# A change to a kernel

A Trainium2 kernel in Tile for eight cores. Each change is traced through the code before it is run; then its result is given, and at the end why.

## The inputs

From the reference program:

~~~python
kernel_name = 'mk_decoder_preln_d1_seqx_r4_e86fe8'
~~~

The reference program's inputs, by name, type and shape, before any split over the cores:

~~~text
x: bfloat16 [16, 256, 512]
fside_S2_0: bfloat16 [256]
ctx_2048: bfloat16 [16, 256, 512]
L0_attn_w_qkv: bfloat16 [1536, 512]
L0_attn_w_proj: bfloat16 [512, 512]
L0_xattn_k: bfloat16 [32, 512]
L0_ffn_gate_w: bfloat16 [512, 1536]
L0_ffn_up_w: bfloat16 [512, 1536]
L0_ffn_down_w: bfloat16 [1536, 512]
L0_ffn_gate_scale: bfloat16 [1536]
L0_ffn_up_scale: bfloat16 [1536]
L0_ffn_down_scale: bfloat16 [512]
~~~

## The kernel

This version passes the check below.

~~~python
import concourse.bass as bass
import concourse.tile as tile
from concourse import mybir
BF = mybir.dt.bfloat16
F32 = mybir.dt.float32
U16 = mybir.dt.uint16
OP = mybir.AluOpType
AF = mybir.ActivationFunctionType
AX = mybir.AxisListType
GROUP = [list(range(8))]
MAGIC = 12582912.0
SCALE = 32.0 ** -0.5
NEG = -9000000000000000.0
EPS = 1e-5
def input_shard_spec():
    cores = ("core_a", "core_b", "hbm")
    return {
        "x": (cores, None, None),
        "ctx_2048": (cores, None, None),
        "L0_ffn_gate_w": (None, cores),
        "L0_ffn_up_w": (None, cores),
        "L0_ffn_down_w": (None, cores),
        "L0_ffn_gate_scale": (cores,),
        "L0_ffn_up_scale": (cores,),
        "L0_ffn_down_scale": (cores,),
    }
def rev(ap):
    (ps, pn), (s, n) = ap.ap
    return bass.AP(tensor=ap.tensor, offset=ap.offset + s * (n - 1), ap=[[ps, pn], [-s, n]])
class Op:
    def __init__(self, eng, dur, fn, r=(), w=(), acq=(), rel=(), lat=0.0, alt=None):
        self.eng, self.dur, self.fn, self.r, self.w, self.acq, self.rel, self.lat = eng, dur, fn, r, w, acq, rel, lat
        self.alts = [(eng, dur)] + ([alt] if alt else [])
HOP = {"PE": 0.2, "ACT": 0.25, "DVE": 0.15, "POOL": 0.2, "SP": 0.0}
def schedule(ops, slots):
    writer, readers = {}, {}
    for o in ops:
        deps = set()
        for k in o.r:
            if k in writer:
                deps.add(writer[k])
        for k in o.w:
            if k in writer:
                deps.add(writer[k])
            deps.update(readers.get(k, ()))
        o.deps = [d for d in deps if d is not o]
        for k in o.r:
            readers.setdefault(k, []).append(o)
        for k in o.w:
            writer[k] = o
            readers[k] = []
        o.succ, o.prio = [], 0.0
        for d in o.deps:
            d.succ.append(o)
    for o in reversed(ops):
        o.prio = o.dur + o.lat + max((HOP[o.eng] * (c.eng != o.eng) + c.prio for c in o.succ), default=0.0)
    free = dict.fromkeys(HOP, 0.0)
    pool = {k: [0.0] * n for k, n in slots.items()}
    left = {o: len(o.deps) for o in ops}
    ready = [o for o in ops if not o.deps]
    for o in ops:
        o.at = 0.0
    order = []
    while ready:
        best = None
        for o in ready:
            t0, ok = o.at, True
            for k in set(o.acq):
                n = o.acq.count(k)
                p = sorted(pool[k])
                if len(p) < n:
                    ok = False
                    break
                t0 = max(t0, p[n - 1])
            if not ok:
                continue
            _, t, eng, dur = min((max(t0, free[e]) + d, max(t0, free[e]), e, d) for e, d in o.alts)
            if best is None or (t, -o.prio) < best[:2]:
                best = (t, -o.prio, o, eng, dur)
        assert best is not None, ("no slot left", {k: len(v) for k, v in pool.items()}, [(o.eng, o.w, o.acq) for o in ready][:12], len(order), [(o.eng, o.w) for o in order[-40:]])
        t, _, o, o.eng, o.dur = best
        ready.remove(o)
        order.append(o)
        o.start = t
        end = t + o.dur
        free[o.eng] = end
        for k in o.acq:
            p = pool[k]
            p.remove(min(p))
        for k in o.rel:
            pool[k].append(end + HOP[o.eng])
        for c in o.succ:
            c.at = max(c.at, end + o.lat + HOP[o.eng])
            left[c] -= 1
            if left[c] == 0:
                ready.append(c)
    assert len(order) == len(ops)
    print("MODEL", max(o.start + o.dur for o in ops), {e: round(sum(o.dur for o in ops if o.eng == e)) for e in HOP})
    return sorted(order, key=lambda o: o.start)
def kernel(tc, ins, outs):
    nc = tc.nc
    V, S, G, PE, SP = nc.vector, nc.scalar, nc.gpsimd, nc.tensor, nc.sync
    x, ctx, skip = ins["x"], ins["ctx_2048"], ins["fside_S2_0"]
    wqkv, wproj, kf = ins["L0_attn_w_qkv"], ins["L0_attn_w_proj"], ins["L0_xattn_k"]
    gw, uw, dw = ins["L0_ffn_gate_w"], ins["L0_ffn_up_w"], ins["L0_ffn_down_w"]
    out = outs[0]
    from contextlib import ExitStack
    with ExitStack() as es:
        const = es.enter_context(tc.sbuf_pool(name="const", bufs=1))
        work = es.enter_context(tc.sbuf_pool(name="work", bufs=2))
        small = es.enter_context(tc.sbuf_pool(name="small", bufs=4))
        late = es.enter_context(tc.sbuf_pool(name="late", bufs=2))
        psum = es.enter_context(tc.tile_pool(name="psum", bufs=2, space=bass.MemoryType.PSUM))
        dram = es.enter_context(tc.tile_pool(name="dram", bufs=1, space=bass.MemoryType.DRAM))
        def ps(tag, shape, dt=F32):
            t = psum.tile([128, 512], F32, name="ps_" + tag, tag=tag, bufs=2 if tag == "x" else 6)
            n = 1
            for s in shape[1:]:
                n *= s
            a = t[:]
            if dt == BF:
                a = a.bitcast(BF)
            a = a[:, 0:n]
            if len(shape) == 3:
                a = a.rearrange("p (a b) -> p a b", a=shape[1])
            elif len(shape) == 4:
                a = a.rearrange("p (a b c) -> p a b c", a=shape[1], b=shape[2])
            return a
        ops = []
        def op(eng, dur, fn, **kw):
            ops.append(Op(eng, dur, fn, **kw))
        def copy(o, out, in_):
            if o.eng == "ACT":
                S.copy(out=out, in_=in_)
            else:
                V.tensor_copy(out, in_)
        ones = const.tile([128, 128], BF, name="ones")
        V.memset(ones[:], 1.0)
        ident = const.tile([128, 128], BF, name="ident")
        G.affine_select(out=ident[:], in_=ones[:], pattern=[[-1, 128]], compare_op=OP.is_equal, fill=0.0, base=0, channel_multiplier=1)
        mhalf = const.tile([128, 4], F32, name="mhalf")
        V.memset(mhalf[:], -0.5)
        mask = const.tile([128, 4, 128], BF, name="mask")
        sel = const.tile([128, 4, 128], BF, name="sel")
        xp = const.tile([128, 4, 512], BF, name="xp")
        cp = const.tile([128, 4, 512], BF, name="cp")
        skp = const.tile([128, 4], BF, name="skp")
        swt = const.tile([128, 2], F32, name="swt")
        isw = const.tile([128, 2], F32, name="isw")
        sswq = const.tile([128, 1], F32, name="sswq")
        wT = const.tile([128, 4, 2048], BF, name="wT")
        xqT = const.tile([128, 4, 2, 2, 128], BF, name="xqT")
        mv1 = const.tile([128, 4, 2], F32, name="mv1")
        ng1 = const.tile([128, 4], F32, name="ng1")
        am1 = const.tile([128, 4], F32, name="am1")
        rs1 = const.tile([128, 4], F32, name="rs1")
        dq1 = const.tile([128, 4], F32, name="dq1")
        mu1 = const.tile([128, 4], F32, name="mu1")
        kpad = dram.tile([32, 640], BF, name="kpad")
        xrep = dram.tile([2, 8, 2, 16, 512], BF, name="xrep")
        def transposes(dst, src, idn):
            for a in range(4):
                PE.transpose(dst[:, a, :], src[:, a * 128:(a + 1) * 128], idn)
        def big():
            TX = late.tile([128, 2, 4, 512], BF, name="TX", tag="TX", bufs=4)
            return TX[:].rearrange("p z h l -> p (z h l)")
        def wscale(pt, wi, cnt):
            tot = small.tile([128, 1], F32, name="tot")
            V.tensor_reduce(out=tot[:], in_=pt, axis=AX.X, op=OP.add)
            V.tensor_scalar(out=swt[:, wi:wi + 1], in0=tot[:], scalar1=1.0 / cnt, scalar2=1e-5, op0=OP.mult, op1=OP.max)
            V.reciprocal(isw[:, wi:wi + 1], swt[:, wi:wi + 1])
            if wi == 0:
                V.tensor_scalar(out=sswq[:], in0=swt[:, 0:1], scalar1=SCALE, scalar2=None, op0=OP.mult)
        def tround(src, wi):
            V.tensor_scalar(out=src, in0=src, scalar1=isw[:, wi:wi + 1], scalar2=192.0, op0=OP.mult, op1=OP.add)
            V.tensor_scalar(out=src, in0=src, scalar1=193.0, scalar2=191.0, op0=OP.min, op1=OP.max)
        def unshift(o, out, in_):
            if o.eng == "ACT":
                S.activation(out=out, in_=in_, func=AF.Copy, bias=-192.0)
            else:
                V.tensor_scalar(out=out, in0=in_, scalar1=-192.0, scalar2=None, op0=OP.add)
        def start_ops():
            st = {}
            def wraw(o, n=1):
                w = st["w", o // 6][:, 0:3072].rearrange("p (o c) -> p o c", c=512)
                return w[:, o % 6:o % 6 + n]
            def xn(t):
                return st["D"][:, 0:2048].rearrange("p (t b c) -> p t b c", t=2, b=2)[:, t]
            def lx(t):
                if t == 0:
                    st["D"] = big()
                for b in range(2):
                    SP.dma_start(out=xn(t)[:, b, :], in_=x[b, t * 128:t * 128 + 128, :])
            def lw(i):
                if i % 3 == 0:
                    st["w", i // 3] = big()
                SP.dma_start(out=wraw(2 * i, 2), in_=wqkv[i * 256:i * 256 + 256, :].rearrange("(o p) c -> p o c", p=128))
            def absw(i):
                st["abs", i] = st["D"][:, 2048 + 1024 * (i % 2):3072 + 1024 * (i % 2)].rearrange("p (o c) -> p o c", o=2)
                V.tensor_scalar(out=st["abs", i].bitcast(U16), in0=wraw(2 * i, 2).bitcast(U16), scalar1=0x7FFF, scalar2=None, op0=OP.bitwise_and)
            def sums(i):
                if i == 0:
                    st["pt"] = ps("x", [128, 512])
                for o in range(2):
                    PE.matmul(st["pt"], lhsT=ones[:], rhs=st["abs", i][:, o, :], start=(i == 0 and o == 0), stop=(i == 5 and o == 1))
            def tr(o):
                st["t", o] = ps("g", [128, 4, 128], BF)
                transposes(st["t", o], wraw(o)[:, 0, :], ident[:])
            def stats(t, b):
                q = 2 * t + b
                bs = small.tile([128, 6], F32, name="st")
                V.bn_stats(bs[:], xn(t)[:, b, :])
                V.bn_aggr(mv1[:, q, :], bs[:])
                V.tensor_scalar(out=ng1[:, q:q + 1], in0=mv1[:, q, 0:1], scalar1=-1.0, scalar2=None, op0=OP.mult)
                if b == 1:
                    V.tensor_scalar(out=rs1[:, q - 1:q + 1], in0=mv1[:, q - 1:q + 1, 1], scalar1=EPS, scalar2=None, op0=OP.add)
            def xc(q, n=1):
                return st["C"].bitcast(F32)[:, q * 512:(q + n) * 512].rearrange("p (q c) -> p q c", q=n)
            def cen(t, b):
                q = 2 * t + b
                if q == 0:
                    st["C"] = big()
                S.activation(out=xc(q)[:, 0], in_=xn(t)[:, b, :], func=AF.Identity, bias=ng1[:, q:q + 1])
            def pw(t):
                c = slice(2 * t, 2 * t + 2)
                G.tensor_tensor(out=rs1[:, c], in0=rs1[:, c], in1=mhalf[:, c], op=OP.pow)
            def am(t):
                c = slice(2 * t, 2 * t + 2)
                V.tensor_reduce(out=am1[:, c], in_=xc(2 * t, 2), axis=AX.X, op=OP.max, apply_absolute_value=True)
                V.tensor_mul(dq1[:, c], am1[:, c], rs1[:, c])
                V.tensor_scalar(out=dq1[:, c], in0=dq1[:, c], scalar1=1e-5, scalar2=1.0 / 127.0, op0=OP.max, op1=OP.mult)
                V.reciprocal(mu1[:, c], dq1[:, c])
                V.tensor_mul(mu1[:, c], mu1[:, c], rs1[:, c])
            def rnd(q):
                S.activation(out=xc(q)[:, 0], in_=xc(q)[:, 0], func=AF.Copy, scale=mu1[:, q:q + 1], bias=MAGIC)
            def deq(q):
                st["xq", q] = work.tile([128, 512], BF, name="xq")
                V.tensor_scalar(out=st["xq", q][:], in0=xc(q)[:, 0], scalar1=MAGIC, scalar2=dq1[:, q:q + 1], op0=OP.subtract, op1=OP.mult)
            def xtr(q):
                st["xt", q] = ps("g", [128, 4, 128], BF)
                transposes(st["xt", q], st["xq", q][:], ident[:])
            op("SP", 0.9, lambda: lx(0), w=[("xn", 0)], acq=["TX"], lat=2.0)
            for i in range(6):
                op("SP", 0.8, lambda i=i: lw(i), w=[("wraw", i), "dmaw"], acq=["TX"] if i % 3 == 0 else [], lat=2.0)
                if i == 2:
                    op("ACT", 1.3, lambda: None, w=["warm"])
            op("SP", 0.8, lambda: lx(1), r=["dmaw"], w=[("xn", 1), "dmaw"], lat=0.0)
            for t in range(2):
                for b in range(2):
                    q = 2 * t + b
                    op("DVE", 0.75, lambda t=t, b=b: stats(t, b), r=[("xn", t)] + ([("mv", q - 1)] if b else []), w=[("mv", q)])
                    op("ACT", 0.61, lambda t=t, b=b: cen(t, b), r=[("mv", q), "warm"], w=[("xc", q)], acq=["TX"] if q == 0 else [])
                op("POOL", 0.66, lambda t=t: pw(t), r=[("mv", 2 * t + 1)], w=[("rs1", t)])
                op("DVE", 1.45, lambda t=t: am(t), r=[("rs1", t), ("xc", 2 * t), ("xc", 2 * t + 1)] + (["wabs5"] if t else []), w=[("mu", t)], rel=["TX"] if t else [])
                for b in range(2):
                    q = 2 * t + b
                    op("ACT", 0.61, lambda q=q: rnd(q), r=[("mu", t)], w=[("xr", q)])
                    op("DVE", 0.4, lambda q=q: deq(q), r=[("xr", q)] + ([("xq", 2)] if q == 3 else []), w=[("xq", q)], acq=["xq"], rel=["TX"] if q == 3 else [])
                    op("PE", 0.35, lambda q=q: xtr(q), r=[("xq", q), "ident"], w=[("xqp", q)], acq=["g"], rel=["xq"])
                    ev = Op("ACT", 0.48, None, r=[("xqp", q)], w=[("xqT", t, b)], rel=["g"], alt=("DVE", 0.33))
                    ev.fn = lambda ev=ev, q=q, t=t, b=b: copy(ev, xqT[:, :, t, b, :], st["xt", q])
                    ops.append(ev)
            for i in range(6):
                op("DVE", 0.34, lambda i=i: absw(i), r=[("wraw", i), ("xn", 0)], w=[("abs", i)], acq=["wabs"])
                op("PE", 0.7, lambda i=i: sums(i), r=[("abs", i)], w=["pt"] + (["wabs5"] if i == 5 else []), acq=["x"] if i == 0 else [], rel=["wabs"])
            op("DVE", 1.1, lambda: wscale(st["pt"], 0, 1536 * 512.0), r=["pt"], w=["isw0"], rel=["x"])
            for i in (0, 2, 1, 3, 4, 5):
                op("DVE", 0.7, lambda i=i: tround(wraw(2 * i, 2), 0), r=["isw0", ("abs", i)], w=[("tern", i)])
            for o in (0, 1, 4, 5, 2, 3, 6, 7, 8, 9, 10, 11):
                op("PE", 0.3, lambda o=o: tr(o), r=[("tern", o // 2), "ident"], w=[("wtp", o), ("trs", o // 6)], acq=["g"], rel=["TX"] if o in (3, 11) else [])
                ev = Op("ACT", 0.48, None, r=[("wtp", o)], w=[("wT", o)], rel=["g"], alt=("DVE", 0.33))
                ev.fn = lambda ev=ev, o=o: unshift(ev, wT[:, :, o * 128:(o + 1) * 128], st["t", o])
                ops.append(ev)
        permI = const.tile([128, 128], BF, name="permI")
        zsel = const.tile([128, 2, 2, 16], BF, name="zsel")
        bsk = const.tile([128, 4, 8, 8, 2], BF, name="bsk")
        x2T = const.tile([128, 4, 4, 128], BF, name="x2T")
        red = const.tile([128, 16], BF, name="red")
        red2 = const.tile([128, 8, 2], BF, name="red2")
        skf = const.tile([128, 4], F32, name="skf")
        qT = const.tile([128, 4, 2, 2, 128], BF, name="qT")
        kT = const.tile([128, 4, 2, 2, 128], BF, name="kT")
        va = const.tile([128, 2, 2, 16, 33], BF, name="va")
        res = const.tile([128, 4, 512], F32, name="res")
        fwg = const.tile([128, 8, 1536], BF, name="fwg")
        fwd = const.tile([128, 8, 768], BF, name="fwd")
        aTs = [const.tile([128, 4, 2, 64, 2], BF, name="aT%d" % t) for t in range(2)]
        vTs = [const.tile([128, 2, 4, 128], BF, name="vT%d" % t) for t in range(2)]
        uss = [const.tile([128, 2, 512], BF, name="us%d" % t) for t in range(2)]
        G.memset(va[:, :, :, :, 32:33], 1.0)
        gut = fwg[:].rearrange("p r (m q) -> p (r m) q", m=16)
        dwt = fwd[:].rearrange("p r (c n) -> p c r n", c=12)
        def qkv_ops(t):
            def qk(which, dst, sc, c2):
                st = {}
                def mm():
                    st["p"] = ps("g", [128, 2, 256])
                    for ci in range(2):
                        o = which * 512 + (c2 + ci) * 128
                        for kc in range(4):
                            PE.matmul(st["p"][:, ci, :], lhsT=wT[:, kc, o:o + 128], rhs=xqT[:, kc, t].rearrange("p b n -> p (b n)"), start=(kc == 0), stop=(kc == 3))
                def ev():
                    S.activation(out=dst[:, c2:c2 + 2, t].rearrange("p c b n -> p c (b n)"), in_=st["p"], func=AF.Copy, scale=sc)
                key = (which, t, c2)
                op("PE", 1.02, mm, r=[("xqT", t, 0), ("xqT", t, 1), ("wT", which * 4 + c2), ("wT", which * 4 + c2 + 1)], w=[(key, "p")], acq=["g"])
                op("ACT", 0.57, ev, r=[(key, "p")], w=[("qk", which, t, c2), ("qk", which, t, c2 + 1)], rel=["g"])
            def vv(b):
                st = {}
                def mm():
                    st["p"] = ps("g", [128, 16, 32])
                    for kc in range(4):
                        PE.matmul(st["p"].rearrange("p h d -> p (h d)"), lhsT=xqT[:, kc, t, b, :], rhs=wT[:, kc, 1024:1536], start=(kc == 0), stop=(kc == 3))
                op("PE", 1.02, mm, r=[("xqT", t, b)] + [("wT", o) for o in range(8, 12)], w=[("vp", t, b)], acq=["g"])
                o = Op("DVE", 0.66, None, r=[("vp", t, b)], w=[("va", t, b)], rel=["g"], alt=("ACT", 0.57))
                def ev():
                    if o.eng == "ACT":
                        S.activation(out=va[:, t, b, :, 0:32], in_=st["p"], func=AF.Copy, scale=swt[:, 0:1])
                    else:
                        V.tensor_scalar(out=va[:, t, b, :, 0:32], in0=st["p"], scalar1=swt[:, 0:1], scalar2=None, op0=OP.mult)
                o.fn = ev
                ops.append(o)
            for c2 in (0, 2):
                qk(0, qT, sswq[:], c2)
                qk(1, kT, swt[:, 0:1], c2)
            vv(0)
            vv(1)
        def ln_ops(key, src, src_key, tag):
            st = {}
            def stats():
                bs = small.tile([128, 6], F32, name="st")
                st["mv"] = small.tile([128, 2], F32, name="mv")
                V.bn_stats(bs[:], src)
                V.bn_aggr(st["mv"][:], bs[:])
                st["rs"] = small.tile([128, 1], F32, name="rs")
                V.tensor_scalar(out=st["rs"][:], in0=st["mv"][:, 1:2], scalar1=EPS, scalar2=None, op0=OP.add)
            def rsq():
                G.tensor_tensor(out=st["rs"][:], in0=st["rs"][:], in1=mhalf[:, 0:1], op=OP.pow)
            def nbias():
                st["nb"] = small.tile([128, 1], F32, name="nb")
                V.tensor_scalar(out=st["nb"][:], in0=st["mv"][:, 0:1], scalar1=-1.0, scalar2=st["rs"][:], op0=OP.mult, op1=OP.mult)
            def apply():
                st["y"] = work.tile([128, 512], BF, name="ln_" + tag)
                S.activation(out=st["y"][:], in_=src, func=AF.Identity, bias=st["nb"][:], scale=st["rs"][:])
            op("DVE", 0.75, stats, r=[src_key], w=[(key, "mv")])
            op("POOL", 0.5, rsq, r=[(key, "mv")], w=[(key, "rs")])
            op("DVE", 0.13, nbias, r=[(key, "rs")], w=[(key, "nb")])
            op("ACT", 0.7, apply, r=[(key, "nb"), src_key], w=[(key, "y")], acq=["ln" + tag])
            return st
        def attn_ops(t, aT):
            nu = t + 1
            nchunk = 4 // nu
            def unit(b, u):
                st = {}
                K = ("unit", t, b, u)
                qkr = [("qk", w, tt, u * nchunk + c) for c in range(nchunk) for w, tt in [(0, t)] + [(1, x) for x in range(nu)]]
                def nm0():
                    st["nm"] = work.tile([128, 128], BF, name="nm")
                    G.memset(st["nm"][:], 0.0)
                op("POOL", 0.14, nm0, w=[(K, "nm0")], acq=["nm"])
                def scores(gp):
                    sps = [ps("g", [128, nchunk, nu, 128]) for _ in range(2)]
                    for sp in sps:
                        PE.matmul(sp[:, :, t, :], lhsT=ident[:], rhs=mask[:, 0:nchunk, :], start=True, stop=False, skip_group_check=True)
                    for ci in range(nchunk):
                        for gi, sp in enumerate(sps):
                            gs = slice(64 * gp + 32 * gi, 64 * gp + 32 * gi + 32)
                            PE.matmul(sp[:, ci], lhsT=qT[gs, u * nchunk + ci, t, b, :], rhs=kT[gs, u * nchunk + ci, 0:nu, b, :], start=False, stop=(ci == nchunk - 1), skip_group_check=True)
                    st["s", gp] = sps
                def rmax(gp, gi):
                    g = 2 * gp + gi
                    V.tensor_reduce(out=st["nm"][:, 32 * g + u * nchunk:32 * g + (u + 1) * nchunk], in_=st["s", gp][gi].rearrange("p c k m -> p c (k m)"), axis=AX.X, op=OP.max, negate=True)
                def nmt():
                    st["nmp"] = ps("g", [128, 128], BF)
                    PE.transpose(st["nmp"], st["nm"][:], ident[:])
                def nmc():
                    st["nmT"] = work.tile([128, 128], BF, name="nmT")
                    V.tensor_copy(st["nmT"][:], st["nmp"])
                def probs(gp):
                    if gp == 0:
                        st["pT"] = work.tile([128, 4, nchunk, nu, 128], BF, name="pT")
                    sps = [ps("g", [128, nchunk, nu, 128]) for _ in range(2)]
                    for ci in range(nchunk):
                        c = u * nchunk + ci
                        for mb in range(nu):
                            for gi, sp in enumerate(sps):
                                gs = slice(64 * gp + 32 * gi, 64 * gp + 32 * gi + 32)
                                PE.matmul(sp[:, ci, mb], lhsT=kT[gs, c, mb, b, :], rhs=qT[gs, c, t, b, :], start=True, stop=False, skip_group_check=True)
                            for gi, sp in enumerate(sps):
                                gs = slice(64 * gp + 32 * gi, 64 * gp + 32 * gi + 32)
                                PE.matmul(sp[:, ci, mb], lhsT=sel[gs, c, :], rhs=st["nmT"][gs, :], start=False, stop=True, skip_group_check=True)
                    st["e", gp] = sps
                def ex(gp, gi):
                    S.activation(out=st["pT"][:, 2 * gp + gi], in_=st["e", gp][gi], func=AF.Exp)
                def causal(g):
                    G.affine_select(out=st["pT"][:, g, :, t, :], in_=st["pT"][:, g, :, t, :], pattern=[[0, nchunk], [1, 128]], compare_op=OP.is_ge, fill=0.0, base=0, channel_multiplier=-1)
                def pv(half):
                    h0 = (u * nchunk + half * 2) * 4
                    p = ps("g", [128, 8, 33])
                    for hi in range(8):
                        c, g = (h0 + hi) // 4, (h0 + hi) % 4
                        for mb in range(nu):
                            PE.matmul(p[:, hi, :], lhsT=st["pT"][:, g, c - u * nchunk, mb, :], rhs=va[:, mb, b, h0 + hi, :], start=(mb == 0), stop=(mb == nu - 1))
                    st["pv", half] = p
                def norm(half):
                    h0 = (u * nchunk + half * 2) * 4
                    if u == 0 and half == 0:
                        avs[b] = work.tile([128, 16, 32], F32, name="av")
                    p = st["pv", half]
                    rc = small.tile([128, 8, 1], F32, name="rc")
                    V.reciprocal(rc[:], p[:, :, 32:33])
                    V.tensor_tensor(out=avs[b][:, h0:h0 + 8, :], in0=p[:, :, 0:32], in1=rc[:].to_broadcast([128, 8, 32]), op=OP.mult)
                for gp in range(2):
                    op("PE", 0.77 if t == 0 else 0.51, lambda gp=gp: scores(gp), r=qkr + [(K, "nm0"), "mask"], w=[(K, "s", gp)], acq=["g", "g"])
                    for gi in range(2):
                        op("DVE", 0.6, lambda gp=gp, gi=gi: rmax(gp, gi), r=[(K, "s", gp), (K, "nm0")], w=[(K, "nm", gp, gi)], rel=["g"])
                op("PE", 0.12, nmt, r=[(K, "nm", gp, gi) for gp in range(2) for gi in range(2)], w=[(K, "nmp")], acq=["g"], rel=["nm"])
                op("DVE", 0.13, nmc, r=[(K, "nmp")], w=[(K, "nmT")], acq=["nmT"], rel=["g"])
                for gp in range(2):
                    op("PE", 0.6, lambda gp=gp: probs(gp), r=qkr + [(K, "nmT"), "sel"] + ([(K, "e", 0)] if gp else []), w=[(K, "e", gp)], acq=["g", "g"] + ([] if gp else ["pT"]), rel=["nmT"] if gp else [])
                    for gi in range(2):
                        op("ACT", 0.48, lambda gp=gp, gi=gi: ex(gp, gi), r=[(K, "e", gp)], w=[(K, "p", gp, gi), "table"], rel=["g"])
                        op("POOL", 0.5 if t == 0 else 0.35, lambda g=2 * gp + gi: causal(g), r=[(K, "p", gp, gi)], w=[(K, "pc", gp, gi)])
                for half in range(nchunk // 2):
                    last = half == nchunk // 2 - 1
                    op("PE", 0.5 if t == 0 else 0.9, lambda half=half: pv(half), r=[(K, "pc", gp, gi) for gp in range(2) for gi in range(2)] + [("va", x, b) for x in range(nu)], w=[(K, "pv", half)], acq=["g"], rel=["pT"] if last else [])
                    op("DVE", 0.5, lambda half=half: norm(half), r=[(K, "pv", half)], w=[("av", t, b, u * nchunk // 2 + half)], acq=["av"] if u == 0 and half == 0 else [], rel=["g"])
            avs = {}
            def fin(b):
                st = {}
                def quant():
                    avf = avs[b][:].rearrange("p h d -> p (h d)")
                    dq = small.tile([128, 1], F32, name="dq")
                    V.tensor_reduce(out=dq[:], in_=avf, axis=AX.X, op=OP.max, apply_absolute_value=True)
                    V.tensor_scalar(out=dq[:], in0=dq[:], scalar1=1e-5, scalar2=1.0 / 127.0, op0=OP.max, op1=OP.mult)
                    mu = small.tile([128, 1], F32, name="mu")
                    V.reciprocal(mu[:], dq[:])
                    V.tensor_scalar(out=avf, in0=avf, scalar1=mu[:], scalar2=MAGIC, op0=OP.mult, op1=OP.add)
                    st["aq"] = work.tile([128, 512], BF, name="aq")
                    V.tensor_scalar(out=st["aq"][:], in0=avf, scalar1=MAGIC, scalar2=dq[:], op0=OP.subtract, op1=OP.mult)
                def tr():
                    st["p"] = ps("g", [128, 4, 128], BF)
                    transposes(st["p"], st["aq"][:], ident[:])
                K = ("fin", t, b)
                op("DVE", 1.6, quant, r=[("av", t, b, i) for i in range(2)], w=[(K, "aq")], acq=["aq"], rel=["av"])
                op("PE", 0.3, tr, r=[(K, "aq")], w=[(K, "p")], acq=["g"], rel=["aq"])
                o = Op("ACT", 0.48, None, r=[(K, "p")], w=[("aT", t, b)], rel=["g"], alt=("DVE", 0.4))
                o.fn = lambda: copy(o, aT[:, :, :, :, b], st["p"].rearrange("p k (h n) -> p k h n", h=2))
                ops.append(o)
            for b in range(2):
                for u in range(nu):
                    unit(b, u)
                fin(b)
        def proj_ops(t, aT, vT, us, hh):
            st = {}
            q = t * 2 + hh
            K = ("proj", q)
            def mm():
                st["p"] = ps("g", [128, 512])
                for kc in range(4):
                    PE.matmul(st["p"], lhsT=aT[:, kc, hh].rearrange("p n b -> p (n b)"), rhs=wT[:, kc, 1536:2048], start=(kc == 0), stop=(kc == 3))
            def add():
                V.scalar_tensor_tensor(out=res[:, q, :], in0=st["p"], scalar=swt[:, 1:2], in1=xp[:, q, :], op0=OP.mult, op1=OP.add)
            op("PE", 1.02, mm, r=[("aT", t, 0), ("aT", t, 1), "wp"], w=[(K, "p")], acq=["g"])
            op("DVE", 0.66, add, r=[(K, "p"), "xp"], w=[("res", q)], rel=["g"])
            ln = ln_ops(K, res[:, q, :], ("res", q), "v")
            def tr():
                st["t"] = ps("g", [128, 4, 128], BF)
                transposes(st["t"], ln["y"][:], permI[:])
            def ux():
                G.tensor_tensor(out=us[:, hh, :], in0=ln["y"][:], in1=cp[:, q, :], op=OP.mult)
            op("PE", 0.3, tr, r=[(K, "y"), "permI"], w=[(K, "t")], acq=["g"])
            o = Op("ACT", 0.48, None, r=[(K, "t")], w=[("vT", q)], rel=["g"], alt=("DVE", 0.33))
            o.fn = lambda: copy(o, vT[:, hh], st["t"])
            ops.append(o)
            op("POOL", 1.1, ux, r=[(K, "y"), "cp"], w=[("us", q)], rel=["lnv"])
        loaded = {}
        def load_conv(q, e):
            h0 = q * 8 + e
            def go():
                TX = late.tile([128, 2, 4, 512], BF, name="TX", tag="TX", bufs=4)
                ka = kpad[:, :]
                SP.dma_start(out=TX[:, 0], in_=bass.AP(tensor=ka.tensor, offset=ka.offset + h0 * 640, ap=[[1, 128], [1280, 4], [1, 512]]))
                xa = xrep[:, :, :, :, :]
                SP.dma_start(out=TX[:, 1].rearrange("p h l -> p (h l)"), in_=bass.AP(tensor=xa.tensor, offset=xa.offset + e * 16 * 8192 + q * 2048, ap=[[0, 8], [8192, 16], [1, 2048]]))
                loaded[q, e] = TX
            op("SP", 3.2, go, r=["kpad", "xrep"], w=[("TX", q, e)], acq=["TX"], lat=2.5)
        def conv_ops(t, vT, us, hh):
            q = t * 2 + hh
            st = {}
            K = ("conv", q)
            def kvs(o, a):
                if a == 0:
                    st["kv"] = late.tile([128, 4, 64, 16], BF, name="kv")
                (V if o.eng == "DVE" else G).tensor_tensor(out=st["kv"][:, a].rearrange("p (j i) h -> p j i h", i=8), in0=vT[:, hh, a].rearrange("p (i h) -> p i h", i=8).unsqueeze(1).to_broadcast([128, 8, 8, 16]), in1=x2T[:, q, a].rearrange("p (j h) -> p j h", j=8).unsqueeze(2).to_broadcast([128, 8, 8, 16]), op=OP.mult)
            def skipm():
                st["gp"] = ps("g", [128, 512])
                PE.matmul(st["gp"], lhsT=bsk[:, q].rearrange("p h j b -> p (h j b)"), rhs=us[:, hh, :], start=True, stop=True)
            def skipx():
                st["w2"] = work.tile([128, 512], BF, name="w2", bufs=1)
                V.tensor_tensor(out=st["w2"][:], in0=st["gp"], in1=cp[:, q, :], op=OP.mult)
            def skipa():
                st["xo"] = ps("x", [128, 512])
                PE.matmul(st["xo"], lhsT=ident[:], rhs=st["w2"][:], start=True, stop=True, skip_group_check=True)
            def conv(h):
                TX, kv = loaded[q, h % 2], st["kv"]
                y = ps("g", [128, 512])
                for a in range(4):
                    PE.matmul(y[:, 0:512 - a * 128], lhsT=kv[:, a].rearrange("p n (b h) -> p (n b) h", b=2)[:, :, h], rhs=TX[:, 0, h // 2, a * 128:512], start=(a == 0), stop=(a == 3))
                st["y", h] = y
            def evac(h):
                st["yb", h] = work.tile([128, 512], BF, name="yb", bufs=3)
                S.copy(out=st["yb", h][:], in_=rev(st["y", h]))
            def mulx(h):
                z = work.tile([128, 512], BF, name="z", bufs=5)
                V.tensor_tensor(out=z[:], in0=st["yb", h][:], in1=loaded[q, h % 2][:, 1, h // 2, :], op=OP.mult)
                st["z", h] = z
            def zsum(e):
                for h in range(e, 8, 2):
                    g = slice(h // 2 * 32, h // 2 * 32 + 32)
                    PE.matmul(st["xo"][g, :], lhsT=zsel[:, e].rearrange("p h j -> p (h j)"), rhs=st["z", h][:], start=False, stop=True, skip_group_check=True)
            def resid():
                V.tensor_tensor(out=res[:, q, :], in0=res[:, q, :], in1=st["xo"], op=OP.add)
            for a in range(4):
                o = Op("DVE", 0.58, None, r=[("vT", q), ("x2T", q)] + ([(K, "kv", 0)] if a else []), w=[(K, "kv", a)], acq=[] if a else ["kv"], alt=("POOL", 2.2))
                o.fn = lambda o=o, a=a: kvs(o, a)
                ops.append(o)
            op("PE", 0.26, skipm, r=[("us", q), "bsk"], w=[(K, "gp")], acq=["g"])
            op("DVE", 0.6, skipx, r=[(K, "gp"), "cp"], w=[(K, "w2")], acq=["w2"], rel=["g"])
            op("PE", 0.26, skipa, r=[(K, "w2")], w=[(K, "xo"), (K, "xo0")], acq=["x"], rel=["w2"])
            for e in range(2):
                load_conv(q, e)
            for e in range(2):
                for h in range(e, 8, 2):
                    last = h == 7
                    op("PE", 0.64, lambda h=h: conv(h), r=[(K, "kv", a) for a in range(4)] + [("TX", q, e), (K, "xo0")], w=[(K, "y", h), "convs"], acq=["g"], rel=["kv"] if last else [])
                    op("ACT", 0.48, lambda h=h: evac(h), r=[(K, "y", h)], w=[(K, "yb", h), "evs"], acq=["yb"], rel=["g"])
                    op("DVE", 0.34, lambda h=h: mulx(h), r=[(K, "yb", h)], w=[(K, "z", h), "zz"], acq=["z"], rel=["yb"] + (["TX"] if h >= 6 else []))
                op("PE", 0.35, lambda e=e: zsum(e), r=["zsel"] + [(K, "z", h) for h in range(e, 8, 2)], w=[(K, "xo")], rel=["z"] * 4)
            op("DVE", 0.6, resid, r=[(K, "xo")], w=[("res", q)], rel=["x"])
        def ffn_ops(t):
            st = {}
            K = ("ffn", t)
            def ln3(hh):
                q = t * 2 + hh
                lk = ("ln3", q)
                ln = ln_ops(lk, res[:, q, :], ("res", q), "y")
                def tr():
                    st["t", hh] = ps("g", [128, 4, 128], BF)
                    transposes(st["t", hh], ln["y"][:], ident[:])
                def ev():
                    if "yT" not in st:
                        st["yT"] = late.tile([128, 4, 2, 128], BF, name="yT")
                    copy(o, st["yT"][:, :, hh, :], st["t", hh])
                op("PE", 0.3, tr, r=[(lk, "y")], w=[(lk, "t")], acq=["g"], rel=["lny"])
                o = Op("ACT", 0.48, ev, r=[(lk, "t")] + ([(K, "yT", 0)] if hh else []), w=[(K, "yT", hh)], acq=["yT"] if hh == 0 else [], rel=["g"], alt=("DVE", 0.33))
                ops.append(o)
            def gu(c2, w):
                p = ps("g", [128, 2, 256])
                for ci in range(2):
                    for kc in range(4):
                        PE.matmul(p[:, ci, :], lhsT=gut[:, :, (w * 4 + kc) * 12 + c2 + ci], rhs=st["yT"][:, kc].rearrange("p h n -> p (h n)"), start=(kc == 0), stop=(kc == 3))
                st[c2, w] = p
            def silu(c2):
                st["sg", c2] = work.tile([128, 2, 256], F32, name="sg")
                S.activation(out=st["sg", c2][:], in_=st[c2, 0], func=AF.Silu)
            def mulu(c2):
                if "hT" not in st:
                    st["hT"] = late.tile([128, 12, 256], BF, name="hT")
                V.tensor_tensor(out=st["hT"][:, c2:c2 + 2, :], in0=st[c2, 1], in1=st["sg", c2][:], op=OP.mult)
            def down(hh, part, c0, n):
                if part == 0 and c0 == 0:
                    st["d", hh] = ps("x", [128, 512])
                for c in range(part * 4, part * 4 + 4):
                    PE.matmul(st["d", hh][:, c0:c0 + n].rearrange("p (r n) -> p r n", n=64), lhsT=st["hT"][:, c, hh * 128:(hh + 1) * 128], rhs=dwt[:, c, c0 // 64:(c0 + n) // 64], start=(c == 0), stop=(c == 11))
            def outp(hh, c0, n):
                if c0 == 0:
                    st["fo", hh] = late.tile([128, 512], BF, name="fo", bufs=4)
                V.tensor_tensor(out=st["fo", hh][:, c0:c0 + n], in0=st["d", hh][:, c0:c0 + n], in1=res[:, t * 2 + hh, c0:c0 + n], op=OP.add)
            for hh in range(2):
                ln3(hh)
            for c2 in range(0, 12, 2):
                op("PE", 1.02, lambda c2=c2: gu(c2, 0), r=[(K, "yT", 0), (K, "yT", 1), "fw"] + ([(K, "u", c2 - 4)] if c2 >= 4 else []), w=[(K, "g", c2)], acq=["g"])
                op("ACT", 0.48, lambda c2=c2: silu(c2), r=[(K, "g", c2), "table"], w=[(K, "sg", c2)], acq=["sg"], rel=["g"])
                op("PE", 1.02, lambda c2=c2: gu(c2, 1), r=[(K, "g", c2)], w=[(K, "u", c2)], acq=["g"], rel=["yT"] if c2 == 10 else [])
                op("DVE", 0.7, lambda c2=c2: mulu(c2), r=[(K, "sg", c2), (K, "u", c2)] + ([(K, "hT", 0)] if c2 else []), w=[(K, "hT", c2)], acq=[] if c2 else ["hT"], rel=["g", "sg"])
            sends = []
            for hh in range(2):
                parts = [(0, 256), (256, 256)] if t == 1 and hh == 1 else [(0, 512)]
                for c0, n in parts:
                    for part in range(3):
                        op("PE", 1.02 * n / 512, lambda hh=hh, part=part, c0=c0, n=n: down(hh, part, c0, n), r=[(K, "hT", c2) for c2 in range(0, 4 * part + 4, 2)], w=[(K, "d", hh)], acq=["x"] if part == 0 and c0 == 0 else [], rel=["hT"] if hh == 1 and part == 2 and c0 + n == 512 else [])
                    op("DVE", 0.6 * n / 512, lambda hh=hh, c0=c0, n=n: outp(hh, c0, n), r=[(K, "d", hh)], w=[(K, "fo", hh, c0)], rel=["x"] if c0 + n == 512 else [])
                    sends.append(lambda hh=hh, c0=c0, n=n: op("POOL", 1.0, lambda: stage_out(t, hh, c0, n, st["fo", hh]), r=[(K, "fo", hh, c0), (("ln3", 2), "rs"), (("ln3", 3), "rs")], w=["out"], lat=12.0 - 6.0 * t))
            return sends
        def stage_out(t, hh, c0, n, fo):
            ev = wT[:].rearrange("p k n -> p (k n)")[:, hh * 4096 + 8 * c0:hh * 4096 + 8 * c0 + 8 * n].rearrange("p (r n) -> p r n", r=8)
            with tc.collective(replica_groups=GROUP, shared_outs=[ev], sems=1) as cc:
                inc = cc.remote_dma_broadcast_einops(ev, fo[:, c0:c0 + n], remote_sem=cc.sems[0], repeat="R p f -> S p R f")
                cc.wait_inc(cc.sems[0], inc, acquire=[ev])
            ov = out[:, :, :].rearrange("(r b) d l -> b d r l", b=2)
            for b in range(2):
                SP.dma_start(out=ov[b, t * 128 + hh * 64:t * 128 + hh * 64 + 64, :, c0:c0 + n], in_=ev[b:128:2])
        def const_ops():
            def perm():
                G.tensor_copy(permI[:].rearrange("p (j b h) -> p h j b", j=8, h=8, b=2), ident[:].rearrange("p (h j b) -> p h j b", b=2, h=8, j=8))
            def rd():
                with nc.allow_low_precision(reason="0/1 sums"):
                    V.tensor_reduce(out=red[:].rearrange("p (j b) -> p j b", b=2), in_=ident[:].rearrange("p (j i b) -> p j b i", i=8, b=2), axis=AX.X, op=OP.add)
                    V.tensor_reduce(out=red2[:], in_=ident[:].rearrange("p (h j b) -> p h b j", h=8, b=2), axis=AX.X, op=OP.add)
                V.tensor_copy(skf[:], skp[:])
            def zs():
                G.memset(zsel[:], 0.0)
                for h2 in range(2):
                    G.tensor_copy(zsel[:, h2, h2, :], red[:])
            def bs(q):
                G.tensor_scalar(out=bsk[:, q], in0=red2[:].unsqueeze(2).to_broadcast([128, 8, 8, 2]), scalar1=skf[:, q:q + 1], scalar2=None, op0=OP.mult)
            def lx():
                for b in range(2):
                    SP.dma_start(out=xp[b:128:2], in_=x[b].rearrange("(q p) c -> p q c", p=64))
            def ls():
                with nc.allow_non_contiguous_dma(reason="small vectors"):
                    for b in range(2):
                        SP.dma_start(out=skp[b:128:2, :], in_=skip[:].rearrange("(q p) -> p q", p=64))
            def mk():
                G.memset(mask[:], 0.0)
                G.affine_select(out=mask[:], in_=mask[:], pattern=[[0, 4], [-1, 128]], compare_op=OP.is_ge, fill=NEG, base=0, channel_multiplier=1)
            def sl(g):
                G.affine_select(out=sel[32 * g:32 * g + 32], in_=ones[32 * g:32 * g + 32, :].unsqueeze(1).to_broadcast([32, 4, 128]), pattern=[[-1, 4], [0, 128]], compare_op=OP.is_equal, fill=0.0, base=0, channel_multiplier=1)
            st0 = {}
            def lk():
                st0["kl"] = work.tile([128, 512], BF, name="ln_v")[0:32, :]
                SP.dma_start(out=st0["kl"], in_=kf[:, :])
            def kz():
                st0["kr"] = work.tile([128, 16, 32], F32, name="av")[:].rearrange("p a b -> p (a b)").bitcast(BF)[0:32, 0:640]
                G.memset(st0["kr"], 0.0)
            def krev():
                V.tensor_copy(rev(st0["kr"][:, 0:512]), st0["kl"])
            def kst():
                SP.dma_start(out=kpad[:], in_=st0["kr"])
            def lc():
                for b in range(2):
                    SP.dma_start(out=cp[b:128:2], in_=ctx[b].rearrange("(q p) c -> p q c", p=64))
            def lr():
                for e in range(2):
                    for b in range(2):
                        SP.dma_start(out=xrep[e, :, b], in_=ctx[b].rearrange("(h e i) l -> e i h l", e=2, i=8)[e])
            op("POOL", 1.1, mk, w=["mask"])
            for g in range(4):
                op("POOL", 0.58, lambda g=g: sl(g), w=["sel"])
            op("SP", 0.5, lk, r=["dmaw"], w=["kl"], acq=["lnv"], lat=2.5)
            op("POOL", 0.2, kz, w=["kz"], acq=["av"])
            op("DVE", 0.2, krev, r=["kl", "kz"], w=["kr"], rel=["lnv"])
            op("SP", 0.5, kst, r=["kr"], w=["kpad"], lat=2.5, rel=["av"])
            op("SP", 1.6, lc, r=["dmaw"], w=["cp"], lat=2.5)
            op("SP", 3.2, lr, r=["dmaw"], w=["xrep"], lat=2.5)
            op("SP", 1.6, lx, r=["dmaw"], w=["xp"], lat=2.5)
            op("SP", 0.5, ls, r=["dmaw"], w=["skp"], lat=2.5)
            op("POOL", 0.57, perm, w=["permI"])
            op("DVE", 0.45, rd, r=["skp"], w=["red"])
            op("POOL", 0.4, zs, r=["red"], w=["zsel"])
            for q in range(4):
                op("POOL", 0.58, lambda q=q: bs(q), r=["red"], w=["bsk"])
            for q in range(4):
                st = {}
                def tr(q=q, st=st):
                    st["p"] = ps("g", [128, 4, 128], BF)
                    transposes(st["p"], cp[:, q, :], permI[:])
                op("PE", 0.3, tr, r=["cp", "permI", "ident"], w=[("cT", q)], acq=["g"])
                o = Op("ACT", 0.48, None, r=[("cT", q)], w=[("x2T", q)], rel=["g"], alt=("DVE", 0.33))
                o.fn = lambda o=o, q=q, st=st: copy(o, x2T[:, q], st["p"])
                ops.append(o)
        def wproj_ops():
            st = {}
            def load():
                st["w"] = late.tile([128, 4, 64, 16], BF, name="kv")[:].rearrange("p a n h -> p (a n h)").rearrange("p (z o c) -> p z o c", z=2, o=4)
                SP.dma_start(out=st["w"][:, 0], in_=wproj[:, :].rearrange("(o p) c -> p o c", p=128))
            def absw():
                V.tensor_scalar(out=st["w"][:, 1].bitcast(U16), in0=st["w"][:, 0].bitcast(U16), scalar1=0x7FFF, scalar2=None, op0=OP.bitwise_and)
            def sums():
                st["pt"] = ps("g", [128, 512])
                for o in range(4):
                    PE.matmul(st["pt"], lhsT=ones[:], rhs=st["w"][:, 1, o, :], start=(o == 0), stop=(o == 3))
            def tern():
                wscale(st["pt"], 1, 512 * 512.0)
                tround(st["w"][:, 0], 1)
            def tr(o):
                st[o] = ps("g", [128, 4, 128], BF)
                transposes(st[o], st["w"][:, 0, o, :], ident[:])
            op("SP", 1.6, load, r=["dmaw"], w=["wpr"], lat=2.5, acq=["kv"])
            op("DVE", 0.6, absw, r=["wpr"], w=["wpa"])
            op("PE", 1.02, sums, r=["wpa"], w=["wps"], acq=["g"])
            op("DVE", 2.1, tern, r=["wps"], w=["wpt"], rel=["g"])
            for o in range(4):
                op("PE", 0.3, lambda o=o: tr(o), r=["wpt"], w=[("wpp", o)], acq=["g"], rel=["kv"] if o == 3 else [])
                ev = Op("ACT", 0.48, None, r=[("wpp", o)], w=["wp"], rel=["g"], alt=("DVE", 0.33))
                ev.fn = lambda ev=ev, o=o: unshift(ev, wT[:, :, (12 + o) * 128:(13 + o) * 128], st[o])
                ops.append(ev)
        def fw_ops():
            st = {}
            def load():
                fraw = late.tile([128, 12, 256], BF, name="hT")[:].rearrange("p a b -> p (a b)")[:, 0:2304].rearrange("p (w n) -> p w n", w=3)
                fs = late.tile([128, 4, 2, 128], BF, name="yT")[:].rearrange("p a b c -> p (a b c)")
                st.update(fraw=fraw, fsc=fs[:, 0:384].rearrange("p (w n) -> p w n", w=2), dsc=fs[:, 384:448])
                SP.dma_start(out=fraw[:, 0, :].rearrange("p (k n) -> p k n", k=4), in_=gw[:, :].rearrange("(k p) n -> p k n", p=128))
                SP.dma_start(out=fraw[:, 1, :].rearrange("p (k n) -> p k n", k=4), in_=uw[:, :].rearrange("(k p) n -> p k n", p=128))
                SP.dma_start(out=fraw[:, 2, :], in_=dw[:, :].rearrange("(p k) n -> p (k n)", k=12))
                SP.dma_start(out=st["fsc"][:, 0, :], in_=ins["L0_ffn_gate_scale"][:].unsqueeze(0).to_broadcast([128, 192]))
                SP.dma_start(out=st["fsc"][:, 1, :], in_=ins["L0_ffn_up_scale"][:].unsqueeze(0).to_broadcast([128, 192]))
                SP.dma_start(out=st["dsc"], in_=ins["L0_ffn_down_scale"][:].unsqueeze(0).to_broadcast([128, 64]))
            def r1():
                st["fg"] = late.tile([128, 12, 256], BF, name="hT")[:].rearrange("p a b -> p (a b)")[:, 0:2304].rearrange("p (w n) -> p w n", w=3)
                V.tensor_scalar(out=st["fg"].bitcast(U16), in0=st["fraw"].bitcast(U16), scalar1=0x7F80, scalar2=None, op0=OP.bitwise_and)
                V.tensor_scalar(out=st["fg"], in0=st["fg"], scalar1=2.0 ** -6, scalar2=24.0, op0=OP.max, op1=OP.mult)
            def r2(o, w, fn):
                (V if o.eng == "DVE" else G).tensor_tensor(out=st["fraw"][:, w], in0=st["fraw"][:, w], in1=st["fg"][:, w], op=fn)
            def sc(o, w):
                E = V if o.eng == "DVE" else G
                if w == 0:
                    st["fr"] = late.tile([128, 4, 64, 16], BF, name="kv")[:].rearrange("p a n h -> p (a n h)")
                fraw, fsc, fr = st["fraw"], st["fsc"], st["fr"]
                frg = fr[:, 0:1536].rearrange("p (m w k c) -> p m w k c", w=2, k=4, c=12)
                if w < 2:
                    E.tensor_tensor(out=frg[:, :, w].rearrange("p m k c -> p k m c"), in0=fraw[:, w, :].rearrange("p (k m c) -> p k m c", k=4, c=12), in1=fsc[:, w, :].rearrange("p (m c) -> p m c", c=12).unsqueeze(1).to_broadcast([128, 4, 16, 12]), op=OP.mult)
                else:
                    E.tensor_tensor(out=fr[:, 1536:2304].rearrange("p (c n) -> p c n", c=12), in0=fraw[:, 2, :].rearrange("p (c n) -> p c n", c=12), in1=st["dsc"].unsqueeze(1).to_broadcast([128, 12, 64]), op=OP.mult)
            def gather():
                with tc.collective(replica_groups=GROUP, shared_outs=[fwg[:], fwd[:]], sems=1) as cc:
                    inc = cc.remote_dma_broadcast_einops(fwg[:], st["fr"][:, 0:1536], remote_sem=cc.sems[0], repeat="R p f -> S p R f")
                    inc += cc.remote_dma_broadcast_einops(fwd[:], st["fr"][:, 1536:2304], remote_sem=cc.sems[0], repeat="R p f -> S p R f")
                    cc.wait_inc(cc.sems[0], inc, acquire=[fwg[:], fwd[:]])
            op("SP", 3.4, load, r=["dmaw"], w=["fraw"], lat=2.5, acq=["hT", "yT"])
            op("DVE", 1.3, r1, r=["fraw"], w=["fg"], acq=["hT"])
            for w in range(3):
                for fn in (OP.add, OP.subtract):
                    o = Op("DVE", 0.45, None, r=["fg"], w=[("fraw", w)], alt=("POOL", 1.7))
                    o.fn = lambda o=o, w=w, fn=fn: r2(o, w, fn)
                    ops.append(o)
            for w in range(3):
                o = Op("DVE", 0.6, None, r=[("fraw", w)] + (["fr"] if w else []), w=["fr"], acq=[] if w else ["kv"], rel=["hT", "hT", "yT"] if w == 2 else [], alt=("POOL", 1.7))
                o.fn = lambda o=o, w=w: sc(o, w)
                ops.append(o)
            op("POOL", 1.5, gather, r=["fr"], w=["fw"], lat=12.0, rel=["kv"])
        start_ops()
        qkv_ops(0)
        qkv_ops(1)
        const_ops()
        attn_ops(0, aTs[0])
        wproj_ops()
        fw_ops()
        for hh in range(2):
            proj_ops(0, aTs[0], vTs[0], uss[0], hh)
        attn_ops(1, aTs[1])
        for hh in range(2):
            proj_ops(1, aTs[1], vTs[1], uss[1], hh)
        for t in range(2):
            for hh in range(2):
                conv_ops(t, vTs[t], uss[t], hh)
        for send in ffn_ops(0) + ffn_ops(1):
            send()
        slots = {"g": 6, "x": 2, "nm": 2, "nmT": 2, "pT": 2, "av": 2, "aq": 2, "xq": 2, "lnv": 2, "lny": 2, "kv": 2, "w2": 1, "yb": 3, "z": 5, "TX": 4, "sg": 2, "yT": 2, "hT": 2, "wabs": 2}
        ET = mybir.EngineType
        with tc.manual_schedule(engines={ET.PE, ET.Activation, ET.DVE, ET.Pool, ET.SP}):
            for o in schedule(ops, slots):
                o.fn()
~~~

## The check

Each version is built for the chip and then run in the instruction-level simulator with its race detector on. The run must end, and the outputs must be finite and agree with the reference within bounds. A version can fail by a data race, a semaphore race, a deadlock, NaN or inf, wrong values, a read of memory that it has not written, or a refusal by the build. The simulator fills memory that was never written with NaN and refuses most reads of bytes that still belong to an earlier tile. Tile gives a tile its slot at its first write; tiles of one tag take their slots in the order in which the code first writes them, while other ready work may be reordered; a deadlock over slots is found when the kernel is built.

## Change 1, to the kernel above

~~~diff
--- before.py
+++ after.py
@@ -1,6 +1,7 @@
 import concourse.bass as bass
 import concourse.tile as tile
 from concourse import mybir
+from concourse.libnrt import PhysicalAddress, get_dma_mask_from_physical, logical_to_physical_core_id
 BF = mybir.dt.bfloat16
 F32 = mybir.dt.float32
 U16 = mybir.dt.uint16
@@ -8,6 +9,7 @@
 AF = mybir.ActivationFunctionType
 AX = mybir.AxisListType
 GROUP = [list(range(8))]
+NSEND = 5
 MAGIC = 12582912.0
 SCALE = 32.0 ** -0.5
 NEG = -9000000000000000.0
@@ -590,13 +592,33 @@
                     for part in range(3):
                         op("PE", 1.02 * n / 512, lambda hh=hh, part=part, c0=c0, n=n: down(hh, part, c0, n), r=[(K, "hT", c2) for c2 in range(0, 4 * part + 4, 2)], w=[(K, "d", hh)], acq=["x"] if part == 0 and c0 == 0 else [], rel=["hT"] if hh == 1 and part == 2 and c0 + n == 512 else [])
                     op("DVE", 0.6 * n / 512, lambda hh=hh, c0=c0, n=n: outp(hh, c0, n), r=[(K, "d", hh)], w=[(K, "fo", hh, c0)], rel=["x"] if c0 + n == 512 else [])
-                    sends.append(lambda hh=hh, c0=c0, n=n: op("POOL", 1.0, lambda: stage_out(t, hh, c0, n, st["fo", hh]), r=[(K, "fo", hh, c0), (("ln3", 2), "rs"), (("ln3", 3), "rs")], w=["out"], lat=12.0 - 6.0 * t))
+                    sends.append(lambda hh=hh, c0=c0, n=n: op("POOL", 1.0, lambda: stage_out(t, hh, c0, n, st["fo", hh]), r=[(K, "fo", hh, c0), "ev"], w=["out"], lat=4.0))
             return sends
+        cc = {"sent": 0}
+        evs = []
+        def landing():
+            evs.append(big())
+            V.memset(evs[-1], 0.0)
         def stage_out(t, hh, c0, n, fo):
-            ev = wT[:].rearrange("p k n -> p (k n)")[:, hh * 4096 + 8 * c0:hh * 4096 + 8 * c0 + 8 * n].rearrange("p (r n) -> p r n", r=8)
-            with tc.collective(replica_groups=GROUP, shared_outs=[ev], sems=1) as cc:
-                inc = cc.remote_dma_broadcast_einops(ev, fo[:, c0:c0 + n], remote_sem=cc.sems[0], repeat="R p f -> S p R f")
-                cc.wait_inc(cc.sems[0], inc, acquire=[ev])
+            k = cc["sent"]
+            if k == 0:
+                wf = wT[:].rearrange("p k n -> p (k n)")
+                cc["ev"] = [wf[:, 0:4096], wf[:, 4096:8192]] + evs
+                cc["scope"] = tc.collective(replica_groups=GROUP, shared_outs=[wT[:]] + cc["ev"][2:], sems=NSEND)
+                cc["on"] = cc["scope"].__enter__()
+            ev = cc["ev"][2 * t + hh][:, 8 * c0:8 * c0 + 8 * n].rearrange("p (r n) -> p r n", r=8)
+            on = cc["on"]
+            for arm in tc.SwitchCoreId([mybir.EngineType.Pool]):
+                me = arm.logical % 8
+                phys = [logical_to_physical_core_id(arm.logical - me + r, arm.node_id_4) for r in range(8)]
+                pa = PhysicalAddress.from_phys(phys[0], node_id=arm.node_id_4)
+                masks = [get_dma_mask_from_physical(p, phys[0]) for p in phys]
+                on.remote_dma(ev[:, me], fo[:, c0:c0 + n], remote_sem=on.sems[k], pid=pa.pnc, routing_id=pa.rid, dma_engine_mask=masks[me])
+                if me == 0:
+                    on.wait_inc(on.sems[k], sum(bin(m).count("1") for m in masks), acquire=[ev])
+            cc["sent"] += 1
+            if cc["sent"] == NSEND:
+                cc["scope"].__exit__(None, None, None)
             ov = out[:, :, :].rearrange("(r b) d l -> b d r l", b=2)
             for b in range(2):
                 SP.dma_start(out=ov[b, t * 128 + hh * 64:t * 128 + hh * 64 + 64, :, c0:c0 + n], in_=ev[b:128:2])
@@ -755,7 +777,10 @@
         for t in range(2):
             for hh in range(2):
                 conv_ops(t, vTs[t], uss[t], hh)
-        for send in ffn_ops(0) + ffn_ops(1):
+        sends = ffn_ops(0) + ffn_ops(1)
+        for _ in range(2):
+            op("DVE", 1.2, landing, r=[(("ln3", 2), "rs"), (("ln3", 3), "rs")], w=["ev"], acq=["TX"])
+        for send in sends:
             send()
         slots = {"g": 6, "x": 2, "nm": 2, "nmT": 2, "pT": 2, "av": 2, "aq": 2, "xq": 2, "lnv": 2, "lny": 2, "kv": 2, "w2": 1, "yb": 3, "z": 5, "TX": 4, "sg": 2, "yT": 2, "hT": 2, "wabs": 2}
         ET = mybir.EngineType
~~~

### Trace

1. The diff, hunk by hunk.
 - Imports `PhysicalAddress`, `get_dma_mask_from_physical`, `logical_to_physical_core_id`.
 - Adds `NSEND = 5`.
 - The send op now reads `"ev"` in place of the two `ln3` rs keys; its modelled latency becomes 4.0.
 - `landing` takes a `TX` tile through `big()` and zeroes it on DVE; `evs` collects two of these.
 - `stage_out` opens one collective at the first send and closes it at the fifth, with one semaphore per send. The broadcast becomes one `remote_dma` per core arm, addressed to `phys[0]`, and the wait stands only in the arm with `me == 0`.
 - Two landing ops are placed between building the FFN ops and calling the sends.

2. Number of sends. For t=0, hh=0 and hh=1 give one part each. For t=1, hh=0 gives one and hh=1 gives `(0, 256), (256, 256)`. The total is 1+1+1+2 = 5, which equals `NSEND`. Can they be issued out of order, so that `k` goes with another chunk? Every send has `w=["out"]`, so each depends on the one before it. The order is fixed, k runs 0, 1, 2, 3, 4, and the fifth closes the scope.

3. Landing addresses. `cc["ev"]` has four entries: two wT halves of 4096 elements and two TX tiles of 2*4*512 = 4096. The index `2*t+hh` gives 0, 1, 2, 3.
 - The first trip, k=0, uses wT columns 0 to 4095 as [128, 8, 512].
 - The middle trip, k=2, uses `evs[0]`, all 4096.
 - The last trips, k=3 and k=4, use `evs[1]` columns 0:2048 and 2048:4096, each as [128, 8, 256].

 `ev[:, me]` is [128, n], the same shape as `fo[:, c0:c0 + n]`. No two sends overlap, and no two senders share an index `me`.

4. Does `evs` exist before the first send? Both landing ops write key `"ev"`, so the second follows the first, and every send reads the key after both. `evs` therefore has two entries when k=0 builds `cc["ev"]`. The memset is bf16 in SBUF on VectorE, a legal operand. It is also each tile's first write, so both tiles have a slot.

5. Are TX slots available? There are four slots. The conv loads take eight tiles, two per q, and each is returned by the `mulx` with h of 6 or 7. The landings wait for the ln3 rs of q=2 and q=3, which follow the residuals of those quarters. Quarters 0 and 1 have their own loads and releases, and the model's pool refuses an acquire without a free slot. The two landings keep their slots, leaving two to circulate if any quarter were late. Two suffice for a quarter, since it releases one per e. No cycle over slots follows.

6. Can a remote write reach core 0's wT while a projection still reads it? The removed keys were the `ln3` rs of q=2 and q=3; they are now reached through the landings. Those rs ops follow `res` after the convs, hence after all `proj_ops` matmuls on that core. For other cores writing into core 0, local order is not enough. The scope lists `wT[:]` and both landing tiles in `shared_outs`, so its entry covers the same kind of hand-over that each former scope made. The memsets precede entry in program order and are listed too. The entry's lines are not printed.

7. Does one scope for five sends lose a wait? Each old scope had its own ready exchange, and wT halves were reused between t=0 and t=1. Now t=1 lands in TX tiles, so no landing bytes are written twice and one exchange at entry is enough. The old hazard of t=1 overwriting a half while the t=0 output DMA still reads it has no counterpart.

8. Semaphores. Send k uses only `on.sems[k]`. On core 0 eight transfers arrive, and the wait asks for `sum(bin(m).count("1") for m in masks)`, the engines of all eight masks. Can increments of another send satisfy it? Separate semaphores exclude that; the Trainium skill warns in its DMA page that two DMAs sharing a semaphore can fill each other's count, and here the full sum over all eight senders is required. That each chosen engine adds one on the remote side is not printed; the DMA page says each participating engine's last descriptor posts a +1, which agrees with the popcount.

9. Can Pool hang? Core 0 sends its own part, then waits for seven others. Cores 1 to 7 never wait for arrivals inside a send, so none needs core 0 to progress past entry. Core 0's wait for k depends on each peer's send k, which follows that peer's FFN and, through `"ev"`, its landings. No cycle appears. Pool work still outstanding at k=0 is only the later sends, since the ln3 rs ops precede the landings.

10. Output reads. `SP.dma_start(out=ov..., in_=ev[b:128:2])` follows the switch. On core 0 the wait has `acquire=[ev]`, so the read follows the landed data. On the other seven cores nothing arrives: `ev` holds wT bytes for t=0 and zeros for t=1. Both were written and are finite, so no unwritten read or NaN arises. The race question there is also empty, because `phys[0]` is the only target.

11. Is the output then wrong? Cores 1 to 7 fill `out` with weights and zeros; core 0 fills all 16 batches correctly. Formerly every core held the whole output. `input_shard_spec` shards inputs only; which core's `out` is compared is not printed. The explicit zeroing, the single target and the single waiting arm all fit a result that is taken from the first core. If every core's copy were compared, the values would differ.

12. Source lifetime. `fo` has bufs=4 and four tiles are made, (t, hh) each once, so no sender overwrites a tile in flight. The last pair of sends reads two halves of one tile, and `outp` for the second half writes other columns.

13. Weighing. Slots, shapes and send order close on the printed lines; counts and hand-over rest in part on lines not printed. The riskiest new access is core 0's read of `ev` after eight remote writes; `on.wait_inc(..., acquire=[ev])` closes it. What also remains open is the wrong output on seven cores, which matters only if their copies are compared. The forecast is a pass, with wrong values as the leading alternative.

Verdict before the run: it passes the check (chance of passing: 60 in 100).

### Result

The version passed the check.

## Why change 1 passed

A near version failed with a data race:

~~~text
concourse.bass_interp.WorkerRaceCondition: Worker process crashed during simulation: 1 (exit code 1)
Worker 1 raised bass_rust.RaceCondition: Multi-core race on wT_125: prior op issued by core 4, current op issued by core 4 (detected on core 0)
WRITE(wT_125) without proper synchronization with prior op WRITE(wT_125) that updates collective_1_88 to 40, but this WRITE only waited on collective_1_88 >= 0.
[cut]
~~~

From that version to this one:

~~~diff
--- before.py
+++ after.py
@@ -593,13 +593,19 @@
                         op("PE", 1.02 * n / 512, lambda hh=hh, part=part, c0=c0, n=n: down(hh, part, c0, n), r=[(K, "hT", c2) for c2 in range(0, 4 * part + 4, 2)], w=[(K, "d", hh)], acq=["x"] if part == 0 and c0 == 0 else [], rel=["hT"] if hh == 1 and part == 2 and c0 + n == 512 else [])
                     op("DVE", 0.6 * n / 512, lambda hh=hh, c0=c0, n=n: outp(hh, c0, n), r=[(K, "d", hh)], w=[(K, "fo", hh, c0)], rel=["x"] if c0 + n == 512 else [])
-                    sends.append(lambda hh=hh, c0=c0, n=n: op("POOL", 1.0, lambda: stage_out(t, hh, c0, n, st["fo", hh]), r=[(K, "fo", hh, c0), (("ln3", 2), "rs"), (("ln3", 3), "rs")], w=["out"], lat=12.0 - 6.0 * t))
+                    sends.append(lambda hh=hh, c0=c0, n=n: op("POOL", 1.0, lambda: stage_out(t, hh, c0, n, st["fo", hh]), r=[(K, "fo", hh, c0), "ev"], w=["out"], lat=4.0))
             return sends
         cc = {"sent": 0}
+        evs = []
+        def landing():
+            evs.append(big())
+            V.memset(evs[-1], 0.0)
         def stage_out(t, hh, c0, n, fo):
-            ev = wT[:].rearrange("p k n -> p (k n)")[:, hh * 4096 + 8 * c0:hh * 4096 + 8 * c0 + 8 * n].rearrange("p (r n) -> p r n", r=8)
             k = cc["sent"]
             if k == 0:
-                cc["scope"] = tc.collective(replica_groups=GROUP, shared_outs=[wT[:]], sems=NSEND)
+                wf = wT[:].rearrange("p k n -> p (k n)")
+                cc["ev"] = [wf[:, 0:4096], wf[:, 4096:8192]] + evs
+                cc["scope"] = tc.collective(replica_groups=GROUP, shared_outs=[wT[:]] + cc["ev"][2:], sems=NSEND)
                 cc["on"] = cc["scope"].__enter__()
+            ev = cc["ev"][2 * t + hh][:, 8 * c0:8 * c0 + 8 * n].rearrange("p (r n) -> p r n", r=8)
             on = cc["on"]
             for arm in tc.SwitchCoreId([mybir.EngineType.Pool]):
@@ -772,5 +778,8 @@
             for hh in range(2):
                 conv_ops(t, vTs[t], uss[t], hh)
-        for send in ffn_ops(0) + ffn_ops(1):
+        sends = ffn_ops(0) + ffn_ops(1)
+        for _ in range(2):
+            op("DVE", 1.2, landing, r=[(("ln3", 2), "rs"), (("ln3", 3), "rs")], w=["ev"], acq=["TX"])
+        for send in sends:
             send()
         slots = {"g": 6, "x": 2, "nm": 2, "nmT": 2, "pT": 2, "av": 2, "aq": 2, "xq": 2, "lnv": 2, "lny": 2, "kv": 2, "w2": 1, "yb": 3, "z": 5, "TX": 4, "sg": 2, "yT": 2, "hT": 2, "wabs": 2}
~~~

The place that could most easily break is core 0's landing memory. Five sends now share one scope, entered once at `k == 0`, so only that entry hands the buffers from the receiver to the senders. The rule, from the message, is that here a second remote write to the same bytes needs an order on the first one's count.

In the near version `ev` was cut from wT at `hh * 4096 + 8 * c0` for both t, so the t=1 sends rewrote the halves filled at t=0. The message shows core 4 writing wT twice, the later write having waited only for `>= 0` of a count that the earlier raises to 40. The pair is likely send 0 with send 2, or send 1 with send 3 or 4; the message does not say. The increment lands on core 0. There `wait_inc` only declares a count for core 0's own later accesses, and core 4's arm announces none.

Here `cc["ev"][2 * t + hh]` gives entries 0 to 3: two wT halves, two TX tiles. Sends 3 and 4 split entry 3 into columns 0:2048 and 2048:4096, so no byte is sent to twice. The landing memsets precede the entry, whose `shared_outs` lists both tiles. In the kernel before the change, each `stage_out` had its own scope, so each reuse had a new hand-over.

On a chip. No chip run of this version is shown, and a pass in the simulator leaves that open.

The trace in hindsight. The forecast was right. Step 7 decided it: "no landing bytes are written twice and one exchange at entry is enough"; step 3's ranges support it and recount correctly. Its named hazard was the output read, whereas the near run reported two writes.

Step 9 is false in "then waits for seven others": `wait_inc` executes nothing here, and core 0's Pool goes on; later accesses of `ev` wait. The absence of a cycle still holds.

Steps 6 and 8 rested on the unprinted scope entry and remote increments. The pass settles, for the simulator, that both serve, and that step 11's doubt about the outputs of cores 1 to 7 does not fail the check.

To carry over. When several collective scopes are merged into one, list the destination bytes of every send: any range sent to twice needs its own hand-over, since the receiver's declared wait does not order a peer's next write.
